# Transformer layer: quantized grouped attention, context attention and a feed-forward network

A Trainium2 kernel in raw Bass, and a series of changes to it. Each change is traced through the code, then its result is given.

The kernel normalises the input rows, dequantizes key, value and query weights from codes and scales, and then goes through 64 slots, one per query head and sequence, in `each_group`. In a slot the tensor engine makes causal scores, projected queries, weighted values and output-projection units; the vector, scalar and Pool engines do the softmax, the rotary step and the high and low fp16 splits, while the sync queue loads pieces and transposes probabilities into `probT`. Output units alternate between the two PSUM places of `o_banks`, and `o_add` accumulates them into `x_acc` with scales from `o_now`. From the last slot on come the quantized feed-forward weights (`weight_sums`, `weight_clip`, `weight_diff`, `weight_hi`, `weight_lo`), the context attention and the feed-forward product, row block by row block. Each engine has its own queue, and hand-written semaphore counts order them; many dependent vector instructions wait on `own`.

## The inputs

The reference program's inputs, by name, type and shape:

~~~text
x: float32 [2, 512, 1024]
ctx_4096: float32 [2, 1024, 1024]
L0_attn_q_codes: int32 [1024, 4096]
L0_attn_q_scales: float32 [8, 4096]
L0_attn_k_codes: int32 [1024, 1024]
L0_attn_k_scales: float32 [8, 1024]
L0_attn_v_codes: int32 [1024, 1024]
L0_attn_v_scales: float32 [8, 1024]
L0_attn_o_codes: int32 [4096, 1024]
L0_attn_o_scales: float32 [32, 1024]
L0_xattn_x1_scale: float32 [1]
L0_xattn_x1_zp: float32 [1]
L0_xattn_x2_scale: float32 [1]
L0_xattn_x2_zp: float32 [1]
L0_ffn_weight: float32 [1024, 1024]
~~~

## The kernel

This version passes the check below. Parts that the changes do not touch are left out, as marked.

~~~python
from contextlib import ExitStack
import numpy as np
import concourse.bass as bass
from concourse import mybir
ALU = mybir.AluOpType
ACT = mybir.ActivationFunctionType
AX_X = mybir.AxisListType.X
F32 = mybir.dt.float32
F16 = mybir.dt.float16
BF16 = mybir.dt.bfloat16
I32 = mybir.dt.int32
P = 128
B, S, D = 2, 512, 1024
NH, NKV, HD, GS = 32, 8, 128, 128
RF = NH // NKV
TT = B * S // P
TB = S // P
KB = D // P
CTX = 1024
NB = D // S
EPS = 1e-5
LN_AT_ONCE = 4
CODE_ZERO = 8.0
SOFT_SCALE = float(HD) ** -0.5
MASKED = -1e30
QMAX = 255.0
Q_MID = 128.0
ROUND = 1.5 * 2.0 ** 23
H_UP = 2.0 ** 10
W_UP = 2.0 ** 12
K_UP = W_UP / 4
Q_UP = W_UP * SOFT_SCALE * 4
P_UP = 2.0 ** 15
O_UP = 2.0 ** 6
F_UP = 2.0 ** 14
PIECE = 512
CHUNK = 8 * PIECE
KV_CHUNKS = 4
KV_TILES = 8 * KV_CHUNKS
ROPE_KV = KV_TILES // 2
SLOTS = B * RF
N_SLOTS = NKV * SLOTS
FIRST_PIECES = 8 * KV_CHUNKS + 2 * B
N_CUT = 8 * KV_CHUNKS + NH * B
NEXT_FROM = SLOTS // 2
Q_AHEAD = 2
Q_AT = KV_TILES - 4
CB = D // P
UNITS = CB // B
O_LAG = 3
O_BACK = UNITS * O_LAG
N_UNITS = NH * CB
def slot_pieces(i, first, last):
    h, b = divmod(i, B)
    out = [("O", b, h)]
    if not (first if i < NEXT_FROM else last):
        out.append(("Q", (h + 2) % RF, b))
    return list(enumerate(out))
def q_index(g, i):
    if isinstance(g, int) and g == 0 and i < NEXT_FROM:
        return FIRST_PIECES + i
    return g * (2 * SLOTS) + (FIRST_PIECES + 2 * i + 1)
# ... lines 63 to 68 left out
SCALE_ROW = 8 * KV_CHUNKS
O_ROWS = [(0, 8, 1, 4), (4, 12, 2, 56), (60, 124, 1, 4)]
CTX_GROUPS = B * KB // 4
START = ([("stats", t) for t in range(TB)] + [("roots", 0), ("norm", 0), ("norm", 1), ("constants", 0), ("norm", 2)]
# ... lines 73 to 78 left out
SCORE_UNITS = [[(3, 0)], [(2, 0), (0, 384)], [(1, 0)]]
SCORE_AT = {0: 0, 1: 128, 2: 384, 3: 768}
SCORE_COL = {3: 0, 2: 1, 0: 2, 1: 3}
PROB_W = 1280
TURN_STEP = 3
TURN_BLOCKS = 3 * TURN_STEP + TB
TURN_W = TURN_BLOCKS * P
TURN_PARTS = [(2, 3), (0, 1)]
TURN_RUNS = [[(2, 4)], [(0, 1), (1, 2)]]
TURNED = 16 * 2 * len(TURN_PARTS)
def build(nc, x_in, ctx_in, codes, scales, q_scales, q_scalars, ffn_w, rope_cos, rope_sin, ident_in, mask_in, out):
    with ExitStack() as ctx:
        def sb(name, shape, dt):
            return ctx.enter_context(nc.sbuf_tensor(name, shape, dt))
        def psum(name):
            return ctx.enter_context(nc.psum_tensor(name, [P, 2, 512], F32))
        def sem(name):
            return ctx.enter_context(nc.semaphore(name))
# ... lines 97 to 126 left out
        def words(t, pattern, rows):
            return t.rearrange(pattern).bitcast(F32).rearrange("p (r n) -> p r n", r=rows)
# ... lines 129 to 154 left out
        def bw_T(k0, k1, l):
            place, first = bw_place[k0 // 3]
            return place[:, k0 - first:k1 - first, l, :]
        BW_RUNS = [[(0, 3), (3, 4)], [(4, 6), (6, 8)]]
        def i2_tile(m):
            return i2_place[(m // 2) % 2][:, m // 4, m % 2, :]
        def x1_rows(t, h=None):
            c0, c1 = (0, CB) if h is None else (h * UNITS, (h + 1) * UNITS)
            return x_acc[:, c0:c1, t * P:(t + 1) * P]
        def by_block(row):
            return row.rearrange("p (k t) -> p k t", t=P)
# ... lines 166 to 175 left out
        o_table_ready = sem("o_table_ready")
        o_now_ready = sem("o_now_ready")
        piece_scaled = sem("piece_scaled")
        piece_hi = sem("piece_hi")
# ... lines 180 to 255 left out
        def cut_up(n):
            return K_UP if n < 2 * 8 else W_UP if n < 8 * KV_CHUNKS else Q_UP
        def kv_region(m):
            return (w_a, w_b)[m // 8 % 2], m % 8 * PIECE
        def q_region(i):
            return w_a, ((i // B + 2) % RF) * KB * P + (i % B) * PIECE
        def prob_runs(part):
            for a, b in TURN_RUNS[part]:
                w = sum(qb + 1 for qb in range(a, b)) * P
                yield SCORE_AT[a], a * TURN_STEP * P, w
        def unit_of(i, k):
            h, b = divmod(i, B)
            return (h - 2 + b) % RF, (0 if b else UNITS) + k
        def score_bank(i, u):
            return (3 * i + u) % 2
        def known(n):
            return isinstance(n, int)
        def each_group(eng, body):
            body(0)
            with eng.Fori(1, CTX_GROUPS + 1) as g:
                body(g, True)
            with eng.Fori(CTX_GROUPS + 1, NKV - 1) as g:
                body(g)
            body(NKV - 1)
        def ctx_half(g, i):
            q = (g - 1) * SLOTS + i
            dst = i2_place[i // 4][:, bass.ds(g - 1, 1), (i // 2) % 2, (i % 2) * S:(i % 2 + 1) * S]
            return q, dst.rearrange("p a n -> p (a n)")
        block = ctx.enter_context(nc.Block())
        @block.sync
        def _(sp):
            def load_piece(n, r):
                sp.dma_start(stage_c[:, r, :], codes[bass.ds(n, 1), :, :].rearrange("a p n -> (a p) n"))\
                    .then_inc(stage_landed[r], 16)
                sp.dma_start(stage_s[:, r, :],
                             scales[bass.ds(n, 1), :].broadcast_to([P, PIECE])).then_inc(stage_landed[r], 16)
            def load_o(n, r):
                sp.dma_start(stage_o[:, r, :], codes[bass.ds(n, 1), :, :].rearrange("a p n -> (a p) n"))\
                    .then_inc(o_landed[r], 16)
            for t in range(TB):
                sp.dma_start(x_acc[:, t, :], x_rows[t]).then_inc(x_landed[t], 16)
            load_piece(0, 0)
            load_piece(1, 1)
            for t in range(TB, TT):
                sp.dma_start(x_acc[:, t, :], x_rows[t]).then_inc(x_landed[t], 16)
            sp.dma_start(scale_rows, scales[SCALE_ROW:SCALE_ROW + P, :]).then_inc(scale_rows_landed, 16)
            load_o(o_index(0, 0), 0)
            with sp.Fori(1, FIRST_PIECES // 2) as m:
                for r in range(2):
                    sp.wait_ge(piece_done, m * 2 + (r - 1))
                    load_piece(m * 2 + r, r)
            sp.wait_ge(piece_done, FIRST_PIECES - 1)
            load_piece(q_index(0, 0), 0)
            def next_pieces(g, i):
                p = g * SLOTS + i
                after = (g, i + 1) if i + 1 < SLOTS else (g + 1, 0)
                if not (known(p) and FIRST_PIECES + p + 1 >= N_CUT):
                    sp.wait_ge(piece_done, p + FIRST_PIECES)
                    load_piece(q_index(*after), (i + 1) % 2)
                if not (known(p) and p + 1 >= N_SLOTS):
                    if not (known(p) and p == 0):
                        sp.wait_ge(q_ready, p + 1)
                        sp.wait_ge(o_codes_done, p)
                    load_o(o_index(*after), (i + 1) % 2)
            def turn(p):
                for l, done in ((0, prob_hi), (1, prob_lo)):
                    for part, (qa, qz) in enumerate(TURN_PARTS):
                        sp.wait_ge(proj_done, KV_TILES)
                        if l == 0 and part == 0 and not (known(p) and p == 0):
                            sp.wait_ge(pv_done, p)
                        sp.wait_ge(done[part], p + 1)
                        a, z = qa * TURN_STEP, qz * TURN_STEP + qz + 1
                        sp.dma_start_transpose(probT[:, l, a:z, :], prob16[:, l, a * P:z * P])\
                            .then_inc(prob_turned, 16)
            def load_wf(t):
                if t >= 3:
                    sp.wait_ge(wf_ready, t - 2)
                sp.dma_start(wf_raw[t % 3], wf_rows[t]).then_inc(wf_landed[t % 3], 16)
            def body(g, with_ctx=False):
                for i in range(SLOTS):
                    next_pieces(g, i)
                    if known(g) and g == NKV - 1 and i == SLOTS - 1:
                        sp.wait_ge(q_done, N_SLOTS)
                        for t in range(3):
                            load_wf(t)
                    turn(g * SLOTS + i)
            each_group(sp, body)
            def load_xs(t):
                if t >= 2:
                    sp.wait_ge(x1_ready, t - 1)
                sp.dma_start(xs[:, t % 2, :], x_rows[t]).then_inc(xs_landed[t % 2], 16)
            sp.wait_ge(prob_turned, TURNED * N_SLOTS)
            load_xs(0)
            load_xs(1)
            load_wf(3)
            load_wf(4)
            load_xs(2)
            load_wf(5)
            load_xs(3)
            load_wf(6)
            load_xs(4)
            load_wf(7)
            for t in range(5, TT):
                load_xs(t)
            for t in range(TT):
                sp.wait_ge(y_ready, 2 * t + 2)
                sp.dma_start(out_rows[t].rearrange("p (k t) -> p k t", t=P), x1_rows(t)).then_inc(out_stored, 16)
            sp.wait_ge(out_stored, 16 * TT)
        @block.tensor
        def _(pe):
            def three_products(o, stat, mov, first, last):
                pe.matmul(o, stat(0), mov(0), start=first, stop=False)
                pe.matmul(o, stat(0), mov(1), start=False, stop=False)
                return pe.matmul(o, stat(1), mov(0), start=False, stop=last)
            def proj_tile(n, r, w_at, stat_is_weight, tok, swait):
                w, col = w_at
# ... lines 372 to 375 left out
                for kb in range(KB):
# ... lines 377 to 379 left out
                    else:
                        stat = lambda l: hT[:, l, kb, tok:tok + P]
                        mov = lambda l: w[:, l, col + kb * PIECE:col + (kb + 1) * PIECE]
                    last = three_products(proj_ps[:, r, :], stat, mov, kb == 0, kb == KB - 1)
                last.then_inc(proj_done, 1)
            def turn_h(t):
                pe.wait_ge(norm_ready, t + 1)
# ... lines 387 to 393 left out
            def kv_tile(n):
# ... lines 395 to 399 left out
                else:
                    proj_tile(n, n % 2, (w, 0), False, j * P, (piece_done, 8 * c + 8))
            def turn_scales():
                pe.wait_ge(scale_rows_landed, 16)
                for c in range(UNITS):
                    mm = pe.transpose(out_ps[:, 0, c * P:(c + 1) * P], scale_rows[:, c * P:(c + 1) * P], ident[:, :])
                mm.then_inc(scale_rows_turned, 1)
# ... lines 407 to 436 left out
            def scores(p, i, g, u):
                b, r = i % B, score_bank(i, u)
                if u == 0:
                    pe.wait_ge(q_ready, p + 1)
                if not (known(p) and 3 * p + u < 2):
                    pe.wait_ge(exp_done, p * 3 + (u - 1))
                for qb, off in SCORE_UNITS[u]:
                    w = (qb + 1) * P
                    o = score_ps[:, r, off:off + w]
                    q = [q_sb[:, l, qb * P:(qb + 1) * P] for l in range(2)]
                    k = [k_sb[:, bass.ds(g, 1), l, b * S:b * S + w].rearrange("p a t -> p (a t)") for l in range(2)]
                    pe.matmul(o, q[0], k[0], start=True, stop=False)
                    pe.matmul(score_ps[:, r, off + w - P:off + w], ident_b[:, :], mask_b[:, :],
                              start=False, stop=False)
                    pe.matmul(o, q[0], k[1], start=False, stop=False)
                    mm = pe.matmul(o, q[1], k[0], start=False, stop=True)
                mm.then_inc(s_done, 1)
            def weigh(p, i, g):
# ... lines 455 to 462 left out
                                   v_sb[:, bass.ds(g, 1), l, b * TB + kb, :].rearrange("p a d -> p (a d)"),
                                   probT[:, m, at:kb + (TB - 1) * TURN_STEP + 1:TURN_STEP, :],
                                   start=(kb, l, m) == (0, 0, 0), stop=(kb, l, m) == (0, 1, 0))
                mm.then_inc(pv_done, 1)
            def o_unit(p, i, k):
                h, cb = unit_of(i, k)
                o = o_banks[k % 2]
                if k == 0:
                    pe.wait_ge(o_codes_done, p - 2)
                    if cb == 0:
                        pe.wait_ge(ao_ready, p - 1)
                if known(p) and p == O_LAG and k < 2:
                    pe.wait_ge(*((proj_read, KV_TILES), (o_table_ready, 1))[k])
                    pe.wait_ge(*((proj_swapped, KV_TILES), (o_table_ready, 1))[k])
                else:
                    pe.wait_ge(o_added, p * UNITS + (k - O_BACK - 1))
                for b in range(B):
                    for l in range(2):
                        mm = pe.matmul(o[:, b, :], o_codes[:, h, cb * P:(cb + 1) * P],
                                       ao[:, h % 2, l, b * S:(b + 1) * S], start=l == 0, stop=l == 1)
                mm.then_inc(o_done, 1)
            def slot(g, i):
                p = g * SLOTS + i
                prev = (g, i - 1) if i else (g - 1, SLOTS - 1)
                ahead = (g, i + Q_AHEAD) if i < SLOTS - Q_AHEAD else (g + 1, i + Q_AHEAD - SLOTS)
                has_prev = not (known(p) and p == 0)
                has_ahead = not (known(p) and p >= N_SLOTS - Q_AHEAD)
                has_o = not (known(p) and p < O_LAG)
                scores(p, i, g, 0)
                scores(p, i, g, 1)
                if has_o:
                    o_unit(p, i, 0)
                    o_unit(p, i, 1)
                scores(p, i, g, 2)
                if has_ahead:
                    q_part(*ahead, range(0, 3))
                if has_o:
                    o_unit(p, i, 2)
                if has_ahead:
                    q_part(*ahead, range(3, KB))
                if has_prev:
                    weigh(p - 1, prev[1], prev[0])
                if has_o:
                    o_unit(p, i, 3)
            def column_sums(b):
                if b == 0:
                    pe.wait_ge(scal_ready, 1)
                    pe.wait_ge(ctx_free, 2 * B * KB + 1)
                    pe.wait_ge(exp_done, 3 * N_SLOTS)
                for h in range(NB):
                    if b:
                        pe.wait_ge(cc_ready, h + 1)
                    for k in range(KB):
                        mm = pe.matmul(score_ps[:, h, :], ones_b[:, :], i2_tile(b * KB + k)[:, h * S:(h + 1) * S],
                                       start=(k == 0), stop=(k == KB - 1))
                    mm.then_inc(col_summed, 1)
            def turn_weights(t):
                pe.wait_ge(wf_ready, t + 1)
                banks = (score_ps, side_ps)[t % 2]
# ... lines 522 to 575 left out
            def dense(t):
                for h in range(NB):
# ... lines 578 to 585 left out
                    if h == 0 and t + 2 < TT:
                        turn_i1(t + 2)
            def body(g, with_ctx=False):
                for i in range(SLOTS):
                    slot(g, i)
            each_group(pe, body)
            def units(p, i, *ks):
                for k in ks:
                    o_unit(p, i, k)
            units(N_SLOTS, 0, 0, 1)
            column_sums(0)
# ... lines 597 to 625 left out
        def _(act):
# ... lines 627 to 632 left out
            def next_roots(k):
                n_root[0] += 1
                act.wait_ge(var_ready, n_root[0])
                act.activation(root[:, 1, 0:k], root[:, 0, 0:k], ACT.Sqrt).then_inc(root_ready, 1)
# ... lines 637 to 643 left out
            def swap(src, done):
                act.activation(swapped[0:64, :], src[64:128, :], ACT.Copy)
                act.activation(swapped[64:128, :], src[0:64, :], ACT.Copy).then_inc(done, 1)
# ... lines 647 to 652 left out
            def kv_piece(m):
                c = m // 8
                piece(m, m % 2, kv_region(m), cut_up(m), (proj_done, 8 * (c - 1)) if c >= 2 else None)
# ... lines 656 to 677 left out
            def q_swap(p):
                act.wait_ge(q_done, p + 1)
                if not (known(p) and p == 0):
                    act.wait_ge(q_summed, p)
                swap(q_ps, q_swapped)
# ... lines 683 to 706 left out
            def q_cut(p, i):
                if known(p) and p < 2 + B:
                    free = None
                else:
                    free = (q_done, p - (2 + i % B))
                piece(p + FIRST_PIECES, i % 2, q_region(i), Q_UP, free)
            def prob_split(p, part):
                act.wait_ge(norm_done, p * 2 + (part + 1))
# ... lines 715 to 719 left out
            def ao_part(p, i):
                h, b = divmod(i, B)
                act.wait_ge(pv_done, p + 1)
                if not (known(p) and p < 2 * B):
                    act.wait_ge(o_done, p * UNITS + (-UNITS * b - CB))
                act.activation(ao[:, h % 2, 0, b * S:(b + 1) * S], pv_ps, ACT.Copy, scale=O_UP / P_UP)\
                    .then_inc(ao_hi, 1)
            def slot(g, i, with_ctx=False):
# ... lines 728 to 730 left out
                has_ahead = not (known(p) and p >= N_SLOTS - Q_AHEAD)
                has_piece = not (known(p) and p + FIRST_PIECES >= N_CUT)
                if with_ctx:
                    q, dst = ctx_half(g, i)
                    tile = ctx_rows[bass.ds((g - 1) * 4 + i // 2, 1), :, (i % 2) * S:(i % 2 + 1) * S]
                    act.wait_ge(ctx_free, q + 1)
                    act.dma_start(ctx_raw[:, :], tile.rearrange("a p n -> (a p) n")).then_inc(ctx_landed, 16)
                exps(p, i, 0)
                exps(p, i, 1)
                if has_next:
                    q_hi(p + 1)
                exps(p, i, 2)
                if with_ctx:
                    act.wait_ge(ctx_landed, q * 16 + 16)
                    act.activation(ctx_raw[:, :], ctx_raw[:, :], ACT.Identity, scale=scal[:, 5:6],
                                   bias=scal[:, 3:4]).then_inc(ctx_scaled, 1)
                o_cut(p, i)
                if has_piece:
                    q_cut(p, i)
                prob_split(p, 0)
                prob_split(p, 1)
                if with_ctx:
                    act.wait_ge(ctx_clipped, q + 1)
                    act.activation(ctx_raw[:, :], ctx_raw[:, :], ACT.Copy, bias=ROUND).then_inc(ctx_rounded, 1)
                if has_ahead:
                    q_swap(p + Q_AHEAD)
                if with_ctx:
                    act.wait_ge(ctx_rounded, q + 1)
                    act.activation(dst, ctx_raw[:, :], ACT.Copy, bias=-(ROUND + Q_MID)).then_inc(ctx_free, 1)
                if known(p) and p == N_SLOTS - 1:
                    weight_sums(0)
                if has_prev:
                    ao_part(p - 1, (i - 1) % SLOTS)
            for n in range(TB, KV_TILES):
                cut = [m for m in ((n + 8, n + 9) if n == TB else (n + 9,)) if m < FIRST_PIECES]
                kv_part(n, lambda: [kv_piece(m) for m in cut])
                if n == Q_AT + 1:
                    q_swap(0)
                if n == Q_AT + 2:
                    q_hi(0)
            q_swap(1)
            def body(g, with_ctx=False):
                for i in range(SLOTS):
                    slot(g, i, with_ctx)
            def weight_sums(t):
                act.wait_ge(wf_landed[t % 3], 16 * (t // 3 + 1))
                if t >= 2:
                    act.wait_ge(wf_diff, t - 1)
                act.activation(wf_sign[t % 2], wf_raw[t % 3], ACT.Abs, accum_out=sums[:, t % 2:t % 2 + 1])\
                    .then_inc(own_act, 1)
                act.wait_ge(own_act, t + 1)
                act.activation(wf_sign[t % 2], wf_raw[t % 3], ACT.Sign).then_inc(wf_abs, 1)
            def weight_hi(t):
                for u in range(2):
                    act.wait_ge(wf_turned, 2 * t + u + 1)
                    for k0, k1 in BW_RUNS[u]:
                        a, b = (k0 - 4 * u) * P, (k1 - 4 * u) * P
                        ins = act.activation(bw_T(k0, k1, 0)[:, :, t * P:(t + 1) * P],
                                             (score_ps, side_ps)[t % 2][:, u, a:b].rearrange("p (k t) -> p k t", t=P),
                                             ACT.Copy, scale=F_UP)
                    ins.then_inc(wf_hi, 1)
            def x1_scale(t):
                act.wait_ge(x1_normed, t + 1)
                act.activation(xn[t % 2], xn[t % 2], ACT.Identity, scale=scal[:, 4:5],
                               bias=scal[:, 1:2]).then_inc(x1_scaled, 1)
# ... lines 796 to 801 left out
            def i1_T_part(t):
                act.wait_ge(i1_turned, t + 1)
                act.activation(i1_T[:, t % 2, :, :].rearrange("p k t -> p (k t)"),
                               q_ps.bitcast(BF16), ACT.Copy).then_inc(i1T_ready, 1)
            def h3_part(t):
                for u in range(2):
                    act.wait_ge(h3_turned, 2 * t + u + 1)
                    act.activation(h3_T[:, t % 2, 0, 4 * u:4 * u + 4, :],
                                   out_ps[:, u, :].rearrange("p (k t) -> p k t", k=4), ACT.Copy, scale=H_UP)\
                        .then_inc(h3_hi, 1)
            each_group(act, body)
            ao_part(N_SLOTS - 1, SLOTS - 1)
            weight_sums(1)
            weight_sums(2)
            weight_hi(0)
            weight_sums(3)
            weight_hi(1)
            weight_sums(4)
            next_roots(2)
            x1_scale(0)
            weight_hi(2)
            weight_sums(5)
            x1_scale(1)
            x1_sum(0)
            weight_hi(3)
            x1_sum(1)
            weight_sums(6)
            weight_hi(4)
            weight_sums(7)
            for t in range(5, KB):
                weight_hi(t)
# ... lines 833 to 848 left out
        def _(pool):
            def sine(swap_done, n, done):
                pool.wait_ge(swap_done, n + 1)
                pool.tensor_tensor(swapped[:, :], swapped[:, :], sin_t[:, :], ALU.mult).then_inc(done, 1)
            def norm(qb):
                at, w, col = SCORE_AT[qb], (qb + 1) * P, SCORE_COL[qb]
                return pool.tensor_scalar(prob[:, at:at + w], prob[:, at:at + w], row_inv[:, col:col + 1], P_UP,
                                          ALU.mult, ALU.mult)
# ... lines 857 to 862 left out
            def q_lo(p):
                pool.wait_ge(q_hi_done, p + 1)
                pool.tensor_tensor(q_sb[:, 1, :], rot[:, :], q_sb[:, 0, :], ALU.subtract).then_inc(q_ready, 1)
# ... lines 866 to 870 left out
            sine(q_swapped, 1, q_sined)
            def body(g, with_ctx=False):
                for i in range(SLOTS):
                    p = g * SLOTS + i
                    if not (known(p) and p >= N_SLOTS - 1):
                        pool.wait_ge(q_done, p + 1)
                        q_lo(p + 1)
                    pool.wait_ge(proj_done, KV_TILES)
                    pool.wait_ge(inv_ready[0], p + 1)
                    norm(3)
                    norm(2).then_inc(norm_done, 1)
                    norm(0)
                    pool.wait_ge(proj_done, KV_TILES)
                    pool.wait_ge(inv_ready[1], p + 1)
                    norm(1).then_inc(norm_done, 1)
                    if with_ctx:
                        pool.wait_ge(ctx_scaled, (g - 1) * SLOTS + (i + 1))
                    prob_rest(p, 0)
                    if with_ctx:
                        pool.tensor_scalar(ctx_raw[:, :], ctx_raw[:, :], QMAX, 0.0, ALU.min, ALU.max)\
                            .then_inc(ctx_clipped, 1)
                    prob_rest(p, 1)
                    if not (known(p) and p >= N_SLOTS - Q_AHEAD):
                        sine(q_swapped, p + Q_AHEAD, q_sined)
            each_group(pool, body)
            def weight_clip(t):
                pool.wait_ge(wf_abs, t + 1)
                pool.tensor_scalar(wf_raw[t % 3], wf_raw[t % 3], 1.0, -1.0, ALU.min, ALU.max).then_inc(wf_clipped, 1)
# ... lines 899 to 906 left out
        def _(dve):
            chain = [0]
            def then_own(ins):
                chain[0] += 1
                ins.then_inc(own, 1)
                dve.wait_ge(own, chain[0])
            n_root = [0]
            def row_stats(c, t, rows=x1_rows):
                for h in range(NB):
                    ins = dve.bn_stats(stats[:, c, h, :], rows(t, h))
                return ins
            def row_roots(k, last):
                then_own(last)
                for c in range(k):
                    ins = dve.bn_aggr(mean_var[:, c, :], stats[:, c, :, :])
                then_own(ins)
                dve.tensor_scalar(root[:, 0, 0:k], mean_var[:, 0:k, 1], EPS, None, ALU.add).then_inc(var_ready, 1)
                n_root[0] += 1
                dve.wait_ge(root_ready, n_root[0])
                then_own(dve.reciprocal(root[:, 2, 0:k], root[:, 1, 0:k]))
                then_own(dve.tensor_tensor(root[:, 3, 0:k], root[:, 2, 0:k], root[:, 0, 0:k], ALU.mult))
                then_own(dve.tensor_tensor(root[:, 3, 0:k], root[:, 3, 0:k], root[:, 2, 0:k], ALU.mult))
                then_own(dve.tensor_scalar(root[:, 3, 0:k], root[:, 3, 0:k], -0.5, 1.5, ALU.mult, ALU.add))
                then_own(dve.tensor_tensor(root[:, 3, 0:k], root[:, 3, 0:k], root[:, 2, 0:k], ALU.mult))
            def normalise(dst, src, c):
                return dve.tensor_scalar(dst, src, mean_var[:, c, 0:1], root[:, 3, c:c + 1], ALU.subtract, ALU.mult)
            def piece_scale(n, r):
                dve.wait_ge(stage_landed[r], (n - r) * 16 + 32)
                dve.scalar_tensor_tensor(stage_s[:, r, :], stage_c[:, r, :], -CODE_ZERO, stage_s[:, r, :],
                                         ALU.add, ALU.mult).then_inc(piece_scaled, 1)
            def piece_lo(n, r, region, up):
                w, col = region
                dve.wait_ge(piece_hi, n + 1)
                dve.scalar_tensor_tensor(w[:, 1, col:col + PIECE], stage_s[:, r, :], up, w[:, 0, col:col + PIECE],
                                         ALU.mult, ALU.subtract).then_inc(piece_done, 1)
            def kv_pieces(ms):
                for m in ms:
                    piece_scale(m, m % 2)
                for m in ms:
                    piece_lo(m, m % 2, kv_region(m), cut_up(m))
            def kv_part(n, between=(lambda: None, lambda: None)):
                c, j = divmod(n, 8)
# ... lines 949 to 971 left out
            def h_stats(t):
                dve.wait_ge(x_landed[t], 16)
                last_stats[0] = row_stats(t % TB, t, lambda t, h: x_acc[:, t, h * S:(h + 1) * S])
            last_stats = [None]
            def h_norm(t):
                if t >= TB:
                    dve.wait_ge(h_turned, 2 * (t - TB) + 2)
                normalise(hn[:, t % TB, :], x_acc[:, t, :], t % TB).then_inc(norm_ready, 1)
# ... lines 980 to 986 left out
            def constants(_):
                dve.wait_ge(const_landed, 16 * 4)
                dve.tensor_copy(ident_b[:, :], ident[:, :])
                dve.tensor_copy(mask_b[:, :], swapped[:, 0:P])
            steps = {"stats": h_stats, "roots": lambda _: row_roots(TB, last_stats[0]), "norm": h_norm,
                     "split": h_split, "tile": kv_part, "constants": constants}
            for what, n in START:
# ... lines 994 to 1008 left out
            def q_cos(p):
                dve.wait_ge(q_swapped, p + 1)
                dve.tensor_tensor(q_ps, q_ps, cos_t[:, :], ALU.mult).then_inc(q_cosed, 1)
            def q_sum(p):
                dve.wait_ge(q_sined, p + 1)
                dve.wait_ge(q_cosed, p + 1)
                if not (known(p) and p == 0):
                    dve.wait_ge(q_ready, p)
                dve.tensor_tensor(rot[:, :], q_ps, swapped[:, :], ALU.add).then_inc(q_summed, 1)
# ... lines 1018 to 1025 left out
            for n in range(TB, KV_TILES):
                m = n + 9
                between = (lambda: None, lambda: None)
                if m < FIRST_PIECES:
                    cut = (m - 1, m) if n == TB else (m,)
                    between = (lambda: [piece_scale(m, m % 2) for m in cut],
                               lambda: [piece_lo(m, m % 2, kv_region(m), cut_up(m)) for m in cut])
                kv_part(n, between)
                if n == 2 * TB + 1:
# ... lines 1035 to 1039 left out
            q_cos(1)
            def maxima(p, i, u):
                dve.wait_ge(s_done, p * 3 + (u + 1))
                for qb, off in SCORE_UNITS[u]:
                    c = SCORE_COL[qb]
                    ins = dve.tensor_reduce(neg_max[:, c:c + 1],
                                            score_ps[:, score_bank(i, u), off:off + (qb + 1) * P],
                                            AX_X, ALU.max, negate=True)
                ins.then_inc(max_ready, 1)
            def o_scales(g, i):
                j = g * RF + i // B
                of = (g, i // B - 1) if i >= B else (g - 1, RF - 1)
                dve.tensor_copy(o_now[:, of[1] % 2, :],
                                o_table[:, bass.ds(of[0] * SLOTS + of[1] * B, B), :].rearrange("p s c -> p (s c)"))\
                    .then_inc(o_now_ready, 1)
                return j
            def o_add(p, i, k):
                h, cb = unit_of(i, k)
                dve.wait_ge(o_done, p * UNITS + (k + 1 - O_BACK))
                y = x_acc[:, cb, :]
                u = o_banks[k % 2][:, :, :].rearrange("p b s -> p (b s)")
                s = o_now[:, h % 2, cb:cb + 1]
                if known(p) and p < O_LAG + B:
                    ins = dve.tensor_scalar(y, u, s, None, ALU.mult)
                else:
                    ins = dve.scalar_tensor_tensor(y, u, s, y, ALU.mult, ALU.add)
                ins.then_inc(o_added, 1)
            def ao_rest(p, i):
                h, b = divmod(i, B)
                dve.wait_ge(ao_hi, p + 1)
                dve.scalar_tensor_tensor(ao[:, h % 2, 1, b * S:(b + 1) * S], pv_ps, O_UP / P_UP,
                                         ao[:, h % 2, 0, b * S:(b + 1) * S], ALU.mult, ALU.subtract)\
                    .then_inc(ao_ready, 1)
            def slot(g, i):
                p = g * SLOTS + i
                has_prev = not (known(p) and p == 0)
                has_next = not (known(p) and p >= N_SLOTS - 1)
                has_ahead = not (known(p) and p >= N_SLOTS - Q_AHEAD)
                has_o = not (known(p) and p < O_LAG)
                has_piece = not (known(p) and p + FIRST_PIECES >= N_CUT)
                n = p + FIRST_PIECES
                if has_o and not (known(p) and p == O_LAG):
                    o_add(p - 1, (i - 1) % SLOTS, 3)
                if has_o and i % B:
                    j = o_scales(g, i)
                maxima(p, i, 0)
                maxima(p, i, 1)
                if has_next:
                    q_sum(p + 1)
                if has_o and i % B:
                    dve.wait_ge(o_now_ready, j)
                if has_o:
                    o_add(p, i, 0)
                maxima(p, i, 2)
                dve.wait_ge(exp_done, p * 3 + 2)
                dve.reciprocal(row_inv[:, 0:3], row_sum[:, 0:3]).then_inc(inv_ready[0], 1)
                if has_o:
                    o_add(p, i, 1)
                dve.wait_ge(exp_done, p * 3 + 3)
                dve.reciprocal(row_inv[:, 3:4], row_sum[:, 3:4]).then_inc(inv_ready[1], 1)
                if has_piece:
                    piece_scale(n, i % 2)
                if has_o:
                    o_add(p, i, 2)
                if has_piece:
                    piece_lo(n, i % 2, q_region(i), Q_UP)
                if has_ahead:
                    q_cos(p + Q_AHEAD)
                if has_prev:
                    ao_rest(p - 1, (i - 1) % SLOTS)
            def body(g, with_ctx=False):
                for i in range(SLOTS):
                    slot(g, i)
            def weight_diff(t):
                col = t % 2
                dve.wait_ge(wf_abs, t + 1)
                then_own(dve.tensor_scalar(sums[:, 2 + col:3 + col], sums[:, col:col + 1], 1.0 / D, None, ALU.mult))
                dve.wait_ge(wf_clipped, t + 1)
                if t >= 2:
                    dve.wait_ge(wf_turned, 2 * t - 2)
                dve.scalar_tensor_tensor(wf_out[:, col, :], wf_sign[col], sums[:, 2 + col:3 + col], wf_raw[t % 3],
                                         ALU.mult, ALU.subtract).then_inc(wf_diff, 1)
            def weight_lo(t):
                for u in range(2):
                    dve.wait_ge(wf_hi, 2 * t + u + 1)
                    for k0, k1 in BW_RUNS[u]:
                        a, b = (k0 - 4 * u) * P, (k1 - 4 * u) * P
                        cols = slice(t * P, (t + 1) * P)
                        ins = dve.scalar_tensor_tensor(
                            bw_T(k0, k1, 1)[:, :, cols],
                            (score_ps, side_ps)[t % 2][:, u, a:b].rearrange("p (k t) -> p k t", t=P), F_UP,
                            bw_T(k0, k1, 0)[:, :, cols], ALU.mult, ALU.subtract)
                    ins.then_inc(wf_split, 1)
            def column_part(b):
                for h in range(NB):
# ... lines 1135 to 1137 left out
            def x1_part(t):
                dve.wait_ge(y_turned, t + 1)
                dve.wait_ge(xs_landed[t % 2], 16 * (t // 2 + 1))
                y = o_banks[t % 2][:, :, :].rearrange("p h (k t) -> p (h k) t", t=P)
                dve.tensor_tensor(x1_rows(t), y, by_block(xs[:, t % 2, :]), ALU.add).then_inc(x1_ready, 1)
            def x1_stats(c, t):
                dve.wait_ge(x1_ready, t + 1)
                return row_stats(c, t)
            def x1_norm(t, c):
                normalise(by_block(xn[t % 2]), x1_rows(t), c).then_inc(x1_normed, 1)
# ... lines 1148 to 1152 left out
            def x2_part(t):
                b = t // TB
                dve.wait_ge(i1_ready, t + 1)
                then_own(dve.tensor_tensor(sums[:, 6:7], sums[:, 4 + t % 2:5 + t % 2], scal[:, 7:8], ALU.mult))
                for h in range(NB):
                    dve.wait_ge(xat_done, 2 * t + h + 1)
                    y = (rot, swapped)[h][:, :]
                    dve.scalar_tensor_tensor(y, score_ps[:, h, :], sums[:, 6:7], cc[:, b, h * S:(h + 1) * S],
                                             ALU.add, ALU.add).then_inc(x2_ready, 1)
                dve.wait_ge(x2_ready, 2 * t + 2)
                for h in range(NB):
                    x1 = x1_rows(t, h)
                    ins = dve.scalar_tensor_tensor(x1, by_block((rot, swapped)[h][:, :]), scal[:, 9:10], x1,
                                                   ALU.mult, ALU.add)
                then_own(ins)
            def h3_norm(t):
                normalise(by_block(h3[t % 2]), x1_rows(t), 0).then_inc(h3_ready, 1)
# ... lines 1170 to 1176 left out
            def y_part(t, h):
                dve.wait_ge(ffn_done, 2 * t + h + 1)
                x2 = x1_rows(t, h)
                dve.scalar_tensor_tensor(x2, by_block(proj_ps[:, h, :]), 1.0 / (H_UP * F_UP), x2, ALU.mult, ALU.add)\
                    .then_inc(y_ready, 1)
            each_group(dve, body)
            o_add(N_SLOTS - 1, SLOTS - 1, 3)
            o_add(N_SLOTS, 0, 0)
            o_add(N_SLOTS, 0, 1)
            column_part(0)
            ao_rest(N_SLOTS - 1, SLOTS - 1)
            o_add(N_SLOTS, 0, 2)
            o_add(N_SLOTS, 0, 3)
            weight_diff(0)
            j = o_scales(NKV, 1)
            dve.wait_ge(o_now_ready, j)
            o_add(N_SLOTS + 1, 1, 0)
            o_add(N_SLOTS + 1, 1, 1)
            weight_diff(1)
            column_part(1)
            o_add(N_SLOTS + 1, 1, 2)
            o_add(N_SLOTS + 1, 1, 3)
            weight_lo(0)
            o_add(N_SLOTS + 2, 2, 0)
            o_add(N_SLOTS + 2, 2, 1)
            weight_diff(2)
            o_add(N_SLOTS + 2, 2, 2)
            o_add(N_SLOTS + 2, 2, 3)
            weight_lo(1)
            x1_part(0)
            x1_part(1)
            x1_stats(0, 0)
            row_roots(2, x1_stats(1, 1))
            weight_diff(3)
            x1_norm(0, 0)
            x1_norm(1, 1)
            weight_lo(2)
            x1_quant(0)
            weight_diff(4)
            x1_quant(1)
            weight_lo(3)
            x1_part(2)
            weight_diff(5)
            weight_lo(4)
            x1_part(3)
            weight_diff(6)
            weight_lo(5)
            x1_part(4)
            weight_diff(7)
            weight_lo(6)
            x1_part(5)
            weight_lo(7)
            x1_part(6)
            x1_part(7)
            x1_stats(1, 2)
            x2_part(0)
            row_roots(2, row_stats(0, 0))
            h3_norm(0)
            for t in range(TT):
                more = t + 2 < TT
                if t:
                    x2_part(t)
                    last = row_stats(0, t)
                if more and t:
                    last = x1_stats(1, t + 2)
                if t:
                    row_roots(2 if more else 1, last)
                    h3_norm(t)
                if more:
                    x1_norm(t + 2, 1)
                if t == 0:
                    h3_lo(t)
                if t:
                    y_part(t - 1, 0)
                if more:
                    x1_quant(t + 2)
                if t:
                    y_part(t - 1, 1)
                    h3_lo(t)
            y_part(TT - 1, 0)
            y_part(TT - 1, 1)
def _pairs_apart(w):
    r, n = w.shape
    return w.reshape(r, n // HD, HD // 2, 2).transpose(0, 1, 3, 2).reshape(r, n)
def _stream(q, k, v, o, rows):
    q, k = _pairs_apart(q), _pairs_apart(k)
    def heads(w, h, half):
        t = w[:, h * HD:(h + 1) * HD].reshape(KB, rows, HD)[half * 4:half * 4 + 4]
        return t.transpose(1, 0, 2).reshape(rows, PIECE)
    pieces = []
    for c in range(2):
        pieces += [heads(k, c * RF + h, half) for h in range(RF) for half in range(2)]
    for c in range(2):
        pieces += [v.reshape(KB, rows, NKV * HD)[kb][:, c * PIECE:(c + 1) * PIECE] for kb in range(KB)]
# ... lines 1271 to 1288 left out
def kernel(**inputs):
# ... lines 1290 to 1309 left out
    }
    nc = _bacc.Bacc("TRN2", target_bir_lowering=False, num_devices=1)
    arrays = {f"in_{k}_dram": np.ascontiguousarray(v) for k, v in arrays.items()}
    args = [nc.dram_tensor(k, v.shape, mybir.dt.from_np(v.dtype), kind="ExternalInput").ap()
            for k, v in arrays.items()]
    out = nc.dram_tensor("out_0_dram", (B, S, D), F32, kind="ExternalOutput").ap()
# ... lines 1316 to 1319 left out
~~~

## The check

Each version is built for the chip and then run in the instruction-level simulator with its race detector on. The run must end, and the outputs must be finite and agree with the reference within bounds. A version can fail by a data race (a PSUM bank conflict among them), a semaphore race, a deadlock, NaN or inf, wrong values, a read of memory that it has not written, or a refusal by the build. The simulator fills memory that was never written with NaN and refuses most reads of bytes that still belong to an earlier tile.

## Change 1, to the kernel above

~~~diff
--- before.py
+++ after.py
@@ -1078,17 +1078,17 @@
                 has_o = not (known(p) and p < O_LAG)
                 has_piece = not (known(p) and p + FIRST_PIECES >= N_CUT)
                 n = p + FIRST_PIECES
-                if has_o and not (known(p) and p == O_LAG):
-                    o_add(p - 1, (i - 1) % SLOTS, 3)
                 if has_o and i % B:
                     j = o_scales(g, i)
                 maxima(p, i, 0)
-                maxima(p, i, 1)
                 if has_next:
                     q_sum(p + 1)
-                if has_o and i % B:
-                    dve.wait_ge(o_now_ready, j)
+                if has_o and not (known(p) and p == O_LAG):
+                    o_add(p - 1, (i - 1) % SLOTS, 3)
+                maxima(p, i, 1)
                 if has_o:
+                    if i % B:
+                        dve.wait_ge(o_now_ready, j)
                     o_add(p, i, 0)
                 maxima(p, i, 2)
                 dve.wait_ge(exp_done, p * 3 + 2)
~~~

The change moves the previous slot's last `o_add` behind `o_scales`, `maxima(p, i, 0)` and `q_sum`, and puts `maxima(p, i, 1)` after it. Two things are to be checked: whether `o_scales` writes a half of `o_now` that the delayed `o_add` does not read, and whether the `o_added` count that `o_unit(p, i, 1)` awaits can arrive without a cycle through `q_sum` or `maxima`.

`o_scales` runs for odd i and fills half `of[1] % 2` of `o_now`: for i = 1, 3, 5, 7 the heads are 3, 0, 1, 2, so halves 1, 0, 1, 0. The delayed `o_add` belongs to slot i - 1 = 0, 2, 4, 6, for which `unit_of` gives heads 2, 3, 0, 1, so halves 0, 1, 0, 1. The halves differ every time. The wait on `o_now_ready` still precedes `o_add(p, i, 0)`, which reads the new half.

`o_unit(p, i, 1)` waits for `o_added` at 4p - 12, made by the delayed `o_add`. Both `scores` calls that `maxima(p, i, 0)` and `maxima(p, i, 1)` need stand ahead of that unit. `q_sum(p + 1)` waits for `q_sined` and `q_cosed` at p + 2 and `q_ready` at p + 1; the `sine`, `q_cos` and `q_lo` calls for them stand in slot p - 1.

The delayed `o_add` waits for `o_done` at 4p - 12, from unit 3 of slot p - 1. That unit needs `o_added` at 4p - 14, made within slot p - 1. Every path leads back to earlier work, so no circle closes.

Verdict: it passes the check.

Result: the version passed the check.

## Change 2, to the kernel above

~~~diff
--- before.py
+++ after.py
@@ -1093,16 +1093,15 @@
                 maxima(p, i, 2)
                 dve.wait_ge(exp_done, p * 3 + 2)
                 dve.reciprocal(row_inv[:, 0:3], row_sum[:, 0:3]).then_inc(inv_ready[0], 1)
-                if has_o:
-                    o_add(p, i, 1)
+                if has_piece:
+                    piece_scale(n, i % 2)
                 dve.wait_ge(exp_done, p * 3 + 3)
                 dve.reciprocal(row_inv[:, 3:4], row_sum[:, 3:4]).then_inc(inv_ready[1], 1)
                 if has_piece:
-                    piece_scale(n, i % 2)
+                    piece_lo(n, i % 2, q_region(i), Q_UP)
                 if has_o:
+                    o_add(p, i, 1)
                     o_add(p, i, 2)
-                if has_piece:
-                    piece_lo(n, i % 2, q_region(i), Q_UP)
                 if has_ahead:
                     q_cos(p + Q_AHEAD)
                 if has_prev:
~~~

The change moves `piece_scale` and `piece_lo` earlier in the vector engine's slot and places `o_add(p, i, 1)` after them, directly before `o_add(p, i, 2)`. Two things are to be checked: whether `piece_hi` can reach its count without any instruction that waits for the delayed `o_added`, and whether `o_unit` calls still find each `o_banks` bank read before they overwrite it.

The delayed `o_add(p, i, 1)` raises `o_added` to 4p - 10, the count that `o_unit(p, i, 3)` awaits. That unit ends the tensor engine's slot; `scores(p, i, g, 2)` stands ahead of it. On the scalar engine `q_cut(p, i)` follows `exps(p, i, 2)`, which uses those scores, and its `free` is None in slots 0 to 3 and otherwise `q_done` at p - 2 or p - 3, counts of earlier slots. `o_cut(p, i)`, between them, refills codes that the units of slot p - 5 read last. The piece itself was requested by `load_piece` in the sync queue's slot p - 1, after `piece_done` at n - 1 from slot p - 2. So `piece_hi` reaches n + 1 while `o_unit(p, i, 3)` still waits.

The `o_add` calls keep the order 0, 1, 2, 3, so they still make counts 4p - 11, 4p - 10, 4p - 9 and 4p - 8. `o_unit(p, i, 2)` overwrites `o_banks[0]` after 4p - 11, and `o_unit(p, i, 3)` overwrites `o_banks[1]` after 4p - 10, the delayed read. Units 0 and 1 of slot p + 1 wait for 4p - 9 and 4p - 8.

`o_add(p, i, 2)` waits for unit 2, which asks for 4p - 11, so the two adjacent calls cannot block each other, and each bank is read before it is rewritten.

Verdict: it passes the check.

Result: the version passed the check.

## Change 3, to the kernel above

~~~diff
--- before.py
+++ after.py
@@ -757,8 +757,8 @@
                 if with_ctx:
                     act.wait_ge(ctx_rounded, q + 1)
                     act.activation(dst, ctx_raw[:, :], ACT.Copy, bias=-(ROUND + Q_MID)).then_inc(ctx_free, 1)
-                if known(p) and p == N_SLOTS - 1:
-                    weight_sums(0)
+                if known(p) and p >= N_SLOTS - 2:
+                    weight_sums(p - (N_SLOTS - 2))
                 if has_prev:
                     ao_part(p - 1, (i - 1) % SLOTS)
             for n in range(TB, KV_TILES):
~~~

The change calls `weight_sums(0)` in slot `N_SLOTS - 2` and `weight_sums(1)` in slot `N_SLOTS - 1`, leaving the calls after `each_group` unchanged. Two things are to be checked: whether `wf_landed[0]` can reach its count while the scalar engine waits in slot `N_SLOTS - 2`, and whether `own_act` and `wf_abs` advance once for each `t` that their waiters count.

The sync queue calls `load_wf(0)` in slot 63, behind `turn(62)` and `sp.wait_ge(q_done, N_SLOTS)`. The query for slot 63 is made in tensor slot 61, since `Q_AHEAD` is 2. `turn(62)` needs slot 62's probabilities, whose `prob_split` calls stand ahead of `weight_sums(0)` on the scalar queue, and `pv_done` at 62, from `weigh` in tensor slot 62. `next_pieces` of slot 63 waits for nothing, as 100 >= 96 and 64 >= 64. So `wf_landed[0]` reaches 16 while the scalar engine waits.

The scalar queue calls `weight_sums(1)` in slot 63 and again after `each_group(act, body)`. The first call brings `own_act` and `wf_abs` to 2. `weight_clip(1)` waits for exactly that and clips `wf_raw[1]` in place. The second call waits for `wf_landed[1]` at 16, already there, and `if t >= 2` spares it the wait on `wf_diff`.

Its `ACT.Abs` therefore reads `wf_raw[1]` with nothing ordering it against Pool's write. Its `ACT.Sign` then makes `wf_abs` 3, releasing `weight_clip(2)` early; that fault comes later in the queue.

Verdict: it fails with a data race.

Result: the version failed with a data race.

~~~text
RaceCondition: Single-core race (core 0)
READ(hT) without proper synchronization with prior op WRITE(hT) which is Pool instruction #631, but this READ is only synchronized with Pool instructions through #629.
Prior Instruction I-9082 :  PL TensorScalarPtr wait:S[wf_abs]>=2 out=[dt.float32@hT_set+1024:[[8192, 128], [1, 1024]]] in=[dt.float32@hT_set+1024:[[8192, 128], [1, 1024]], 1, -1] op0=AluOpType.min reverse0=False op1=AluOpType.max reverse1=False apply_transpose=False is_tensor_scalar_addr=False is_scalar_tensor_tensor=False is_tensor_tensor_scan=False negate_second_output=False  update:S[wf_clipped]++1
[cut]
~~~
